# A change to a kernel

A Trainium2 kernel in raw Bass. Each change is traced through the code before it is run; then its result is given, and at the end why.

## The inputs

The reference program's inputs, by name, type and shape:

~~~text
L0_attn_X: float32 [4, 1024, 256]
L0_attn_Wq: float32 [256, 256]
L0_attn_Wk: float32 [256, 256]
L0_attn_Wv: float32 [256, 256]
L0_attn_Wo: float32 [256, 256]
L0_ffn_SU_ug: float32 [256]
L0_ffn_SU_dp: float32 [1024]
L0_ffn_Wscale_ug: float32 [2048]
L0_ffn_Wscale_dp: float32 [256]
L0_ffn_W_up: float32 [1024, 256]
L0_ffn_W_gate: float32 [1024, 256]
L0_ffn_W_down: float32 [256, 1024]
~~~

## The kernel

This version passes the check below. Parts that the changes do not touch are left out, as marked.

~~~python
import concourse.bass as bass
from concourse import mybir
from contextlib import ExitStack
F32 = mybir.dt.float32
F32R = mybir.dt.float32r
BF16 = mybir.dt.bfloat16
ALU = mybir.AluOpType
ACT = mybir.ActivationFunctionType
AX = mybir.AxisListType
P = 128
B, T, D, H, DH = (4, 1024, 256, 16, 16)
INTER = 1024
SCALE = DH ** (-0.5)
EPS = 1e-05
CH = 512
NTOK = B * T
NCHUNK = NTOK // CH
QC = T // CH
TPC = CH // P
DC = D // P
# ... lines 21 to 23 left out
NG = H // HG
NU = B * NG
# ... lines 26 to 34 left out
LAST = NCHUNK - 1
# ... lines 36 to 42 left out
STEPS = [(0, (0,)), (0, (1,)), (0, (2, 3))] + [(1, (j,)) for j in range(6)] + [(1, (6, 7))]
NS = len(STEPS)
C0_STEPS = sum(c == 0 for c, _ in STEPS)
first = lambda c, j: max(0, P * j - CH * c)
diagonal = lambda s: P * STEPS[s][1][0] >= CH * STEPS[s][0]
NDIAG = sum(diagonal(s) for s in range(NS))
DIAG_TO = [sum(diagonal(x) for x in range(s + 1)) for s in range(NS)]
def key_blocks(s):
    c, js = STEPS[s]
    at = 0
    for j in js:
        yield j, at, first(c, j), CH - first(c, j)
        at += CH - first(c, j)
WIDTH = [sum(b[3] for b in key_blocks(s)) for s in range(NS)]
nth_step = lambda u, s: NS * u + s
# ... lines 58 to 108 left out
NR = NS // 2
NROUND = NR * (NU + 1)
ROUND_TILES = 4
steps_at = lambda z: (z // NR - 1, 2 * (z % NR)) if z >= NR else None
tiles_at = lambda z: [(z // NR, ROUND_TILES * (z % NR) + k) for k in range(ROUND_TILES)] if z < NR * NU else []
round_of = lambda u, s: NR * (u + 1) + s // 2
PV_BANK = 7
LATE_HALVES = ((PV_BANK, slice(0, CH // 2)), (5, slice(CH // 2, CH)))
END = round_of(NU - 1, 0)
FIN = ((LAST - 1, slice(0, CH)), (LAST, slice(0, CH // 2)), (LAST, slice(CH // 2, CH)))
CHAIN = [{'load': -3, 'recip': -2, 'keep': -1, 'spread': 0, 'scale': 1, 'high': 2, 'low': 2, 'more': 3, 'piece': 5,
          'sum': 5, 'out': 6},
         {'load': 5, 'recip': 6, 'keep': 7, 'spread': 8, 'scale': 9, 'high': 10, 'low': 10, 'more': 11, 'piece': 12,
# ... lines 122 to 127 left out
for what, later in (('load', -2), ('recip', -1), ('keep', -1), ('spread', 0), ('scale', 1), ('high', 2), ('low', 2)):
    chain_at[END + later, what] = LAST - 1
for what, later in (('load', 1), ('recip', 1), ('keep', 2), ('spread', 2), ('scale', 2), ('high', 3), ('low', 3)):
# ... lines 131 to 133 left out
at = lambda z, what: chain_at.get((z, what))
# ... lines 135 to 141 left out
jobs_at = [[] for _ in range(NROUND)]
for v in range(NU):
    jobs_at[NR * v + 2].append(('rows', v, 0))
    jobs_at[NR * v + NR].append(('rows', v, 1))
for (z, what), ch in chain_at.items():
    if what == 'piece':
        jobs_at[z] += [('piece', ch, o) for o in range(DC)]
jobs_at[END + 2].append(('divide', LAST - 1, 0))
for o in range(DC):
    jobs_at[END + 3 + o].append(('piece', LAST - 1, o))
for z in range(NROUND):
    left = slots_at(z) - sum(j[0] == 'piece' for j in jobs_at[z])
# ... lines 154 to 160 left out
for z in range(NROUND - 1):
# ... lines 162 to 166 left out
job_round = {j: z for z in range(NROUND) for j in jobs_at[z]}
# ... lines 168 to 174 left out
    for bank in banks:
        holder[bank] = what
kept_open = False
for z in range(NROUND):
    if z == END + 2:
        give(('late heads', NU - 1, QC - 1), (LATE_HALVES[1][0],))
# ... lines 181 to 191 left out
    spare = [0, 1] if tiles else [4, KEPT] if z < NROUND - 1 else [KEPT, 4]
    ends_kept = kept_open or any(j[0] == 'down' for j in jobs)
    for m, j in enumerate(jobs):
# ... lines 195 to 197 left out
        if turn_of(j) not in bank_of:
            if j[0] == 'down' or (j[:2] != ('piece', LAST - 1) and (m == 0 or (not now and m == 3)) and not ends_kept):
# ... lines 200 to 217 left out
for o in range(DC):
    bank_of['piece', LAST, o, 1] = PAIR_A[o]
    give(('piece', LAST, o, 1), (PAIR_A[o],))
    bank_of['piece', LAST, o, 2] = LATE_HALVES[o][0]
# ... lines 222 to 228 left out
        sem = lambda name: ctx.enter_context(nc.semaphore(name))
# ... lines 230 to 263 left out
    for which, dst, lead, tail in ((0, q, DH, 0), (1, k, 0, IMAGES)):
# ... lines 265 to 320 left out
def hidden_low(pool, sh, n, ib):
    m = nth_hid(n, ib)
    pool.wait_ge(sh.hh_ok, m + 1)
    pool.tensor_tensor(sh.hid_lo[:, ib, :], sh.a_sb[:, m % NA, :], sh.hid_hi[:, ib, :].bitcast(F32),
                       op=ALU.subtract).then_inc(sh.hl_ok, 1)
# ... lines 326 to 328 left out
def first_block(nc, ps, io, scr, sh):
# ... lines 330 to 332 left out
    with ctx:
        sb = lambda name, shape, dt=F32: ctx.enter_context(nc.sbuf_tensor(name, shape, dt))
        sem = lambda name: ctx.enter_context(nc.semaphore(name))
# ... lines 336 to 436 left out
        def _(pool):
# ... lines 438 to 443 left out
            def rotate(c, which):
                pool.wait_ge(turned, 2 * c + which + 1)
                r = rot[which]
                pool.tensor_tensor(r[:, 0, 0, :], r[:, 0, 0, :], r[:, 0, 1, :], op=ALU.subtract)
                pool.tensor_tensor(r[:, 1, 0, :], r[:, 1, 0, :], r[:, 1, 1, :], op=ALU.add).then_inc(rot_ok[which], 1)
            def queries_low(c):
                pool.wait_ge(kind_hi_ok[0], c + 1)
                pool.wait_ge(rot_ok[0], c + 1)
                pool.tensor_tensor(kinds[0][:, 2:4, :], rot[0][:, :, 0, :], kinds[0][:, 0:2, :].bitcast(F32),
                                   op=ALU.subtract).then_inc(kind_lo_ok[0], 1)
            def fold_down(stage):
# ... lines 455 to 460 left out
                for o, op in ((0, ALU.add), (1, ALU.subtract)):
# ... lines 462 to 612 left out
        def _(act):
# ... lines 614 to 621 left out
            def take_xh(c):
# ... lines 623 to 629 left out
                act.copy(xh[c % 2][:, :, :], ps[:, bank:bank + 2, :]).then_inc(xh_ok, 1)
            def kinds_high(c, which):
# ... lines 632 to 634 left out
                act.copy(kinds[which][:, 0:2, :], rot[which][:, :, 0, :]).then_inc(kind_hi_ok[which], 1)
            def take_v(c, n):
# ... lines 637 to 639 left out
                act.copy(v_st[:, n], ps[:, pair_at['V', c] + n, :].rearrange(
# ... lines 641 to 660 left out
            act.copy(wqkv_hi[:, :, 0:2 * D], wqkv[:, :, 0:2 * D]).then_inc(wq_hi, 1)
# ... lines 662 to 666 left out
            act.copy(wqkv_hi[:, :, 2 * D:], wqkv[:, :, 2 * D:]).then_inc(wq_hi, 1)
            ups = lambda k, place: [j for j in jobs_in(k, place) if j[0] == 'up']
            def hidden_high(n, ib):
# ... lines 670 to 672 left out
                act.copy(sh.hid_hi[:, ib, :], sh.a_sb[:, nth_hid(n, ib) % NA, :]).then_inc(sh.hh_ok, 1)
# ... lines 674 to 705 left out
        def _(dve):
# ... lines 707 to 722 left out
            def take_xl(c):
                bank = pair_at['X', c]
                dve.wait_ge(xh_ok, c + 1)
                dve.tensor_tensor(xl[c % 2][:, :, :], ps[:, bank:bank + 2, :], xh[c % 2][:, :, :].bitcast(F32),
                                  op=ALU.subtract).then_inc(xl_ok, 1)
# ... lines 728 to 738 left out
            def kinds_low(c, which):
                dve.wait_ge(kind_hi_ok[which], c + 1)
                dve.tensor_tensor(kinds[which][:, 2:4, :], rot[which][:, :, 0, :], kinds[which][:, 0:2, :].bitcast(F32),
                                  op=ALU.subtract).then_inc(kind_lo_ok[which], 1)
            def fold_down_last():
                dve.wait_ge(d_fold, 2)
                src, dst = (wd[:, i].rearrange('p (a two b) n -> p a two b n', two=2, b=4) for i in range(2))
                for o, op in ((0, ALU.add), (1, ALU.subtract)):
                    last = dve.tensor_tensor(dst[:, :, o], src[:, :, 0], src[:, :, 1], op=op)
                last.then_inc(d_fold, 1)
            def weights_low(i):
                bank = pair_at['W', i]
                dve.wait_ge(w_hi, i + 1)
                if i < NUG:
                    for o in range(DC):
                        cols = slice(UG_PARTS[i] * PART, (UG_PARTS[i] + 1) * PART)
                        last = dve.scalar_tensor_tensor(sh.wug_lo[:, o, cols], ps[:, bank + o, :], su_ug_s[:, o:o + 1],
                                                        sh.wug_hi[:, o, cols].bitcast(F32), ALU.mult, ALU.subtract)
                else:
                    for k in range(4):
                        ib = 4 * (i - NUG) + k
                        last = dve.scalar_tensor_tensor(sh.wd_lo[:, ib, :], ps[:, bank + k // 2, k % 2 * D:(k % 2 + 1) * D],
                                                        su_dp_s[:, ib:ib + 1], sh.wd_hi[:, ib, :].bitcast(F32),
                                                        ALU.mult, ALU.subtract)
                last.then_inc(w_lo, 1)
            def weights_rest(part):
                cols = slice(0, 2 * D) if part == 0 else slice(2 * D, 3 * D)
                dve.wait_ge(wq_hi, part + 1)
                dve.tensor_tensor(wqkv_lo[:, :, cols], wqkv[:, :, cols], wqkv_hi[:, :, cols].bitcast(F32),
                                  op=ALU.subtract).then_inc(wq_ok, 1)
# ... lines 769 to 811 left out
def second_block(nc, ps, io, scr, sh):
# ... lines 813 to 816 left out
    with ctx:
        sb = lambda name, shape, dt=F32: ctx.enter_context(nc.sbuf_tensor(name, shape, dt))
        sem = lambda name: ctx.enter_context(nc.semaphore(name))
# ... lines 820 to 829 left out
        o_raw = [sb(f'o_raw{c}', [P, CH]) for c in range(QC)]
# ... lines 831 to 836 left out
        o_lo = sb('o_lo', [P, DC, CH], F32R)
        res = sb('res', [P, DC, CH])
        wo = res[:, :, 0:D]
        wo_end = res[:, 0, D:2 * D]
        end_hi = sb('end_hi', [P, D], F32R)
        end_lo = sb('end_lo', [P, D], F32R)
        to_rows = sb('to_rows', [P, P])
        fin_hi, fin_lo = (q_s[0][:, half, :, :] for half in range(2))
        late = lambda m: sh.late[:, DC * m:DC * (m + 1), :]
        weights_low = sh.wug_lo[:, :, :].rearrange('p d (s n) -> p (d s) n', n=CH)
        spread_of = lambda ch: late(2) if ch == LAST else spread[:, :, :]
        heads_of = lambda ch: late(3) if ch == LAST else late(4) if ch == LAST - 1 else o_in[:, :, :]
        high_of = lambda ch: weights_low[:, DC:2 * DC, :] if ch == LAST else o_hi[:, :, :]
        low_of = lambda ch: weights_low[:, 2 * DC:3 * DC, :] if ch == LAST else o_lo[:, :, :]
        rest = sh.late[:, 0:2 * DC, :].rearrange('p (s o) n -> p s o n', s=2)
        gate_of = lambda ch, o: (sh.y_sb[:, o, :] if ch == LAST else rest[:, 0, o, :] if ch == LAST - 1
                                 else spread[:, o, :])
        x_of = lambda ch, o: (rest[:, 1, o, :] if ch == LAST
                              else x_sb[:, 2 * o:2 * o + 2, :].rearrange('p t d -> p (t d)') if ch == LAST - 1
                              else o_in[:, o, :])
        res_of = lambda ch, o: spread[:, o, :] if ch == LAST else res[:, o, :]
        parts_of = lambda ch: ([(slice(0, P), slice(0, DC))] if ch < LAST - 1
                               else [(slice(0, rows_of(ch, o)), slice(o, o + 1)) for o in range(DC)])
        ones_set, wo_in, wo_high, wo_ok = (sem('ones1_set'), sem('wo_in'), sem('wo_high'), sem('wo_ok'))
        row_in = [[sem(f'row_in{c}{i}') for i in range(2)] for c in range(QC)]
        tile_ok, tile_read, high_ok, mt_ok, shift_ok = (
            sem('tile_ok'), sem('tile_read'), sem('high_ok'), sem('mt_ok'), sem('shift_ok'))
        scored, exp_ok, cut, pv_ok, o_taken = (
            sem('scored'), sem('exp_ok'), sem('cut'), sem('pv_ok'), sem('o_taken'))
        v_in, v_set = (sem('v_in'), sem('v_set'))
        o_out = [[sem(f'o_out{c}{i}') for i in range(2)] for c in range(QC)]
        x_in, xn_ok, xt_ok, xh_ok, xl_ok = (sem('xb_in'), sem('xbn_ok'), sem('xbt_ok'), sem('xbh_ok'), sem('xbl_ok'))
        sums_in, heads_in, spread_in, more_in, inv_out = (
            [sem(f'{name}{i}') for i in range(2)] for name in ('sums_in', 'heads_in', 'spread_in', 'more_in', 'inv_out'))
        inv_ok, scaled, high, low = (sem('inv_ok'), sem('scaled'), sem('o_high'), sem('o_low'))
        piece_ok, gated_ok, res_ok = (sem('piece_ok'), sem('gated_ok'), sem('res_ok'))
        res_out = [sem(f'res_out{o}') for o in range(DC)]
        zero_ok, end_in, rows_ok, rest_in = (sem('zero_ok'), sem('end_in'), sem('rows_ok'), sem('rest_in'))
        sums_ok, inverted, divided, fin_high, fin_low = (
            sem('sums_ok'), sem('inverted'), sem('divided'), sem('fin_high'), sem('fin_low'))
        last_ok = [sem(f'last_ok{i}') for i in range(2)]
        block = ctx.enter_context(nc.Block())
        pair_round = lambda n, ib: max(job_round.get((kind, n, ib), -1) for kind in ('gate', 'up'))
        ups = lambda z: [j for j in jobs_at[z] if j[0] in ('gate', 'up') and z == pair_round(*j[1:])
                         and (j[0] == 'up' or ('up', *j[1:]) not in jobs_at[z])] if z >= 0 else [
                             j for j in jobs_in(LAST, PLACES - 1) if j[0] == 'up']
        nth_x = lambda n: n - NEARLY - 1
        def heads_stored(eng, u, c):
            b, g = divmod(u, NG)
            eng.wait_ge(o_out[c][b % 2], 16 * (NG * (b // 2) + g + 1))
        end_bank = lambda m, o: bank_of['piece', LAST, o, m] if m else bank_of['piece', LAST - 1, o]
        def add_last_x(eng, m, o):
            cols = FIN[m][1]
            eng.wait_ge(gated_ok, DC * (LAST + m - 1) + o + 1)
            eng.wait_ge(rest_in, 48)
            eng.tensor_tensor(res_of(LAST, o)[:, cols], res_of(LAST, o)[:, cols], x_of(LAST, o)[:, cols],
                              op=ALU.add).then_inc(last_ok[m - 1], 1)
        @block.sync
        def _(eng):
            def load_unit(v, half):
                if v >= 2:
                    eng.wait_ge(scored, NPAIR * nth_step(v - 2, 6 if half == 0 else NS - 1) + NPAIR)
                load_qk(eng, scr, q_s[v % 2], k_s[v % 2], v, half, sh.qk_in[v % 2][half])
            def load_v(v):
                if v:
                    eng.wait_ge(v_set, v)
                b, g = divmod(v, NG)
                eng.dma_start(v_raw[:, :, :], scr['v'][b, g]).then_inc(v_in, 16)
            def load_rows(v, c):
                eng.wait_ge(shift_ok, QC * v + c + 1)
# ... lines 907 to 911 left out
            def store_heads(u, c):
                b, g = divmod(u, NG)
                eng.wait_ge(o_taken, QC * u + c + 1)
                eng.dma_start(scr['heads'][QC * b + c, g], o_raw[c][:, :]).then_inc(o_out[c][b % 2], 16)
# ... lines 916 to 919 left out
            def load_heads(ch):
                b, c = divmod(ch, QC)
                n = groups_of(ch)
                heads_stored(eng, NG * b + n - 1, c)
# ... lines 924 to 957 left out
            def load_more(ch):
                eng.wait_ge(scaled, ch + 1)
                eng.wait_ge(low, ch + 1)
# ... lines 961 to 967 left out
            def store_last(m, o):
                eng.wait_ge(last_ok[m - 1], o + 1)
                cols = FIN[m][1]
# ... lines 971 to 975 left out
            for z in range(NROUND):
# ... lines 977 to 981 left out
                if r == 0 and 2 <= v < NU:
                    load_unit(v, 1)
                if r == 1:
                    if 2 <= v < NU:
                        store_heads(v - 2, 1)
                    if v < NU:
# ... lines 988 to 995 left out
                if r == 2 and 1 <= v < NU:
                    store_heads(v - 1, 0)
                for n in range(NEARLY, LAST):
                    for o in range(DC):
                        if z == job_round.get(('down', n, o, QUARTERS - 1), NROUND) + 1:
# ... lines 1001 to 1003 left out
                if at(z, 'load') is not None:
                    load_heads(at(z, 'load'))
                if at(z, 'keep') is not None:
                    keep_inverse(at(z, 'keep'))
                if at(z, 'spread') is not None and z != END:
                    spread_inverse(at(z, 'spread'))
                if at(z, 'more') is not None:
                    load_more(at(z, 'more'))
                if at(z, 'out') is not None:
                    for o in range(DC):
                        store_out(at(z, 'out'), o)
                if r == 0 and v >= 1:
                    load_rows(v - 1, 1)
                if z == END:
                    spread_inverse(LAST - 1)
                    store_heads(NU - 2, 1)
                if r == 3 and v < NU:
                    load_rows(v, 0)
                    if 2 <= v + 1 < NU:
# ... lines 1023 to 1034 left out
        def _(pool):
# ... lines 1036 to 1051 left out
            def take_values(v):
                pool.wait_ge(v_in, 16 * (v + 1))
                if v >= 2:
                    pool.wait_ge(pv_ok, NS * (v - 1))
# ... lines 1056 to 1064 left out
            def low_part(ch):
                pool.wait_ge(high, ch + 1)
                pool.wait_ge(scaled, ch + 1)
                for rows, o in parts_of(ch):
                    last = pool.tensor_tensor(low_of(ch)[rows, o], heads_of(ch)[rows, o],
                                              high_of(ch)[rows, o].bitcast(F32), op=ALU.subtract)
                last.then_inc(low, 1)
# ... lines 1072 to 1074 left out
                    pool.wait_ge(rest_in, 48)
                else:
                    pool.wait_ge(more_in[ch % 2], 32 * (ch // 2 + 1))
                pool.tensor_tensor(res[:, o, :], res[:, o, :], x_of(ch, o), op=ALU.add).then_inc(res_ok, 1)
            def constants():
                pool.memset(q_s[1][:, :, :, :].bitcast(F32), 0.0)
                pool.memset(k_s[1][:, :, :, :].bitcast(F32), 1.0).then_inc(ones_set, 1)
                for i in range(2):
                    pool.memset(v_ones[i][:, :, :, :], 1.0)
                for which in range(2):
                    pool.wait_ge(sh.qk_out[which], 16 * 4 * NCHUNK)
                pool.memset(wo_end, 0.0).then_inc(zero_ok, 1)
                of_head = sh.ident[:, :].rearrange('p (h r) -> p h r', r=VW)[:, :, DH:DH + 1]
                pool.tensor_copy(to_rows[:, :].rearrange('p (h r) -> p h r', r=VW),
                                 of_head.to_broadcast([P, HG, VW])).then_inc(rows_ok, 1)
            for z in range(NROUND):
                v, r = divmod(z, NR)
                now = steps_at(z)
                if now:
                    for p in range(NPAIR):
                        cut_ahead(*now, p)
                for j in ups(z - 1):
                    hidden(pool, sh, *j[1:])
                    if z - 1 >= NR - 1:
                        hidden_high(*j[1:])
                if now:
                    cut_ahead(now[0], now[1] + 1, 0)
                for j in ups(z - 1):
                    hidden_low(pool, sh, *j[1:])
                if z == 0:
                    constants()
                if now:
# ... lines 1107 to 1113 stand in the diff
                if at(z, 'sum') is not None:
                    for o in range(DC):
# ... lines 1116 to 1121 stand in the diff
        def _(pe):
            def wait_banks(what):
                for kind, n, m, *p in before_of[what]:
                    if kind == 'scores':
                        pe.wait_ge(exp_ok, NPAIR * nth_step(n, m) + p[0] + 1)
                    elif kind == 'tile':
                        pe.wait_ge(tile_read, nth_tile(n, m) + 1)
                    elif kind == 'turn':
                        pe.wait_ge(xl_ok, DC * nth_x(n) + m + 1)
                    elif kind == 'gate':
                        pe.wait_ge(sh.a_ok, nth_hid(n, m) + 1)
                    elif kind == 'up':
                        pe.wait_ge(sh.u_ok, nth_hid(n, m) + 1)
                    elif kind == 'down':
                        pe.wait_ge(sh.y_ok, DC * n + m + 1)
                    elif kind == 'piece':
                        pe.wait_ge(gated_ok, DC * n + m + 1)
                    elif kind == 'divide':
                        pe.wait_ge(divided, n - LAST + 2)
                    else:
                        pe.wait_ge(shift_ok, QC * n + m + 1)
            def max_tile(v, k):
                i, part, w, pairs = TILES[k]
                banks = pair_of['tile', v, k]
                q, keys = (q_s[v % 2], k_s[v % 2])
                if k in (0, LOW_TILES):
                    pe.wait_ge(sh.qk_in[v % 2][int(k > 0)], 16 * QK_LOADS * (v // 2 + 1))
                wait_banks(('tile', v, k))
                masked = len(pairs) == 2
                for n, p in enumerate(pairs):
                    for e in range(2):
                        rows = slice(SLOT * e, SLOT * e + ROWS)
# ... lines 1154 to 1165 left out
            def scores(u, s, p):
                c, js = STEPS[s]
                banks = pair_of['scores', u, s, p]
                if p == 0 and s in (0, C0_STEPS):
# ... lines 1170 to 1178 left out
            def weigh(u, s):
# ... lines 1180 to 1185 left out
                if js[0] == 0 and QC * u + c:
                    pe.wait_ge(o_taken, QC * u + c)
                in_halves = u == NU - 1 and c == QC - 1
                if in_halves and js[0] == 0:
                    wait_banks(('late heads', u, c))
                for j, col, q0, w in key_blocks(s):
                    for bank, queries in LATE_HALVES if in_halves else ((PV_BANK, slice(0, CH)),):
                        lo = max(q0, queries.start)
                        ends = min(TPC * c + queries.stop // P, TB) - 1
                        for h in range(HG if lo < queries.stop else 0):
                            last = pe.matmul(ps[VW * h:VW * (h + 1), bank, lo:queries.stop], v_ones[u % 2][:, j, h, :],
                                             probs[:, nth_step(u, s) % 2, h // 2, h % 2,
                                                   col + lo - q0:col + queries.stop - q0],
                                             start=j == 0, stop=j == ends)
                last.then_inc(pv_ok, 1)
# ... lines 1201 to 1204 left out
                else:
                    pe.wait_ge(high_ok, v + 1)
                m = mx[:, v % 2, 0] if c == 0 else mx_high[:, v % 2]
                pe.transpose(ps[0:TPC * HG, bank_of['rows', v, c], 0:P], m.rearrange('p h t -> p (h t)'),
                             sh.ident[:, :]).then_inc(mt_ok, 1)
            def turn_x(n, d):
                wait_banks(('turn', n, d))
                pe.wait_ge(xn_ok, TPC * (nth_x(n) + 1))
                for t in range(TPC):
                    last = pe.transpose(ps[:, bank_of['turn', n, d], t * P:(t + 1) * P], x_sb[:, t, d * P:(d + 1) * P],
                                        sh.ident[:, :])
                last.then_inc(xt_ok, 1)
            def piece(ch, o, m=0):
                turn, queries = (('piece', ch, o, m), FIN[m][1]) if ch == LAST else (('piece', ch, o), slice(0, CH))
                if m < 2:
                    wait_banks(turn)
                else:
                    pe.wait_ge(o_taken, QC * (NU - 1) + m + 1)
                pe.wait_ge(high, ch + 1)
                pe.wait_ge(low, ch + 1)
                if ch == 0:
                    pe.wait_ge(wo_ok, 1)
                cols = slice(o * P, (o + 1) * P)
                whole = groups_of(ch) == NG
                terms = [(w, a, d) for d in range(DC)
                         for w, a in ((wo_hi, high_of(ch)), (wo_lo, high_of(ch)), (wo_hi, low_of(ch)))]
                for n, (w, a, d) in enumerate(terms):
                    rows = slice(0, rows_of(ch, d))
                    last = pe.matmul(ps[:, bank_of[turn], queries], w[rows, d, cols], a[rows, d, queries], start=n == 0,
                                     stop=whole and n == len(terms) - 1)
                if whole:
                    last.then_inc(piece_ok, 1)
            def end_piece(m, o):
                pe.wait_ge(fin_high, m + 1)
                pe.wait_ge(fin_low, m + 1)
                ch, queries = FIN[m]
                c = ch % QC
                cols = slice(o * P, (o + 1) * P)
                terms = ((end_hi, fin_hi), (end_lo, fin_hi), (end_hi, fin_lo))
                for n, (w, a) in enumerate(terms):
                    last = pe.matmul(ps[:, end_bank(m, o), queries], w[:, cols], a[:, c, queries], start=False,
                                     stop=n == len(terms) - 1)
                last.then_inc(piece_ok, 1)
            def sums_to_rows(m):
                ch, queries = FIN[m]
                wait_banks(('divide', ch, m))
                pe.wait_ge(o_taken, QC * (NU - 1) + m + 1)
                pe.wait_ge(rows_ok, 1)
                pe.matmul(ps[:, bank_of['divide', ch, m], queries], to_rows[:, :], o_raw[ch % QC][:, queries], start=True,
                          stop=True).then_inc(sums_ok, 1)
            def job(j):
                kind, n, m = turn_of(j)
                if kind == 'rows':
                    rows_up(n, m)
                elif kind == 'turn':
                    turn_x(n, m)
                elif kind == 'piece':
                    piece(n, m)
                elif kind == 'divide':
                    sums_to_rows(0)
                elif kind == 'down':
                    if j[3] == 0:
                        wait_banks(turn_of(j))
                    ffn_down(pe, ps, sh, bank_of[turn_of(j)], n, m, j[3])
                else:
                    wait_banks(j)
                    if m == 0 and nth_x(n) >= 0:
                        pe.wait_ge(xh_ok, DC * (nth_x(n) + 1))
                        pe.wait_ge(xl_ok, DC * (nth_x(n) + 1))
                    ffn_features(pe, ps, sh, bank_of[j], m, INTER if kind == 'gate' else 0,
                                 sh.gate_ok if kind == 'gate' else sh.up_ok)
            for z in range(NROUND):
                now, tiles = (steps_at(z), tiles_at(z))
                if now:
                    u, s = now
                    scores(u, s, 0)
                if tiles:
                    max_tile(*tiles[0])
                if now:
                    scores(u, s, 1)
                    if s:
                        weigh(u, s - 1)
                    elif u:
                        weigh(u - 1, NS - 1)
                for t in tiles[1:2]:
                    max_tile(*t)
                if now:
                    scores(u, s + 1, 0)
                    if not tiles:
# ... lines 1294 to 1299 stand in the diff
                            max_tile(*t)
                    job(j)
                if now and tiles:
                    scores(u, s + 1, 1)
                    for t in tiles[3:]:
# ... lines 1305 to 1322 stand in the diff
                w = WIDTH[s]
                n = nth_step(u, s)
                act.wait_ge(scored, NPAIR * n + p + 1)
                if n >= 2:
                    act.wait_ge(pv_ok, n - 1)
                bank = pair_of['scores', u, s, p][0]
                act.activation(probs[:, n % 2, p, :, 0:w], ps[:, bank:bank + 2, 0:w], ACT.Exp,
                               scale=SCALE).then_inc(exp_ok, 1)
            def take_shift(v, c):
                act.wait_ge(mt_ok, QC * v + c + 1)
                if v >= 2:
                    act.wait_ge(row_in[c][v % 2], 32 * (v // 2))
                act.mul(shift[:, v % 2, c, :], ps[0:TPC * HG, bank_of['rows', v, c], 0:P], -1.0).then_inc(shift_ok, 1)
            def normalise(n, t):
                if t == 0:
                    act.wait_ge(x_in, 16 * (nth_x(n) + 1))
                act.activation(x_sb[:, t, :], x_sb[:, t, :], ACT.Identity, bias=sh.shift_x[:, FFN_ORDER[n], t:t + 1],
                               scale=sh.rstd[:, FFN_ORDER[n], t:t + 1]).then_inc(xn_ok, 1)
            def normalise_at(z):
                for n in range(NEARLY + 1, NCHUNK):
                    for t in range(TPC):
                        if z == max(1, job_round['turn', n, 0] - TPC + t):
                            normalise(n, t)
            def take_xh(n, d):
                act.wait_ge(xt_ok, DC * nth_x(n) + d + 1)
                act.wait_ge(sh.gate_ok, IB * n)
                act.wait_ge(sh.up_ok, IB * n)
                act.copy(sh.xh[:, d, :], ps[:, bank_of['turn', n, d], :]).then_inc(xh_ok, 1)
# ... lines 1351 to 1359 stand in the diff
                    heads_stored(act, u - 1, c)
                act.copy(o_raw[c][:, :], ps[:, PV_BANK, :]).then_inc(o_taken, 1)
            def high_part(ch):
                act.wait_ge(scaled, ch + 1)
                act.copy(high_of(ch), heads_of(ch)).then_inc(high, 1)
            def end_high(m):
                ch, queries = FIN[m]
                act.wait_ge(divided, m + 1)
                act.copy(fin_hi[:, ch % QC, queries], o_raw[ch % QC][:, queries]).then_inc(fin_high, 1)
            def job(j):
                kind, n, m = turn_of(j)
                if kind == 'rows':
                    take_shift(n, m)
                elif kind == 'turn':
                    take_xh(n, m)
                elif kind == 'gate':
                    gate_tanh(act, ps, sh, bank_of[j], n, m)
                elif kind == 'up':
                    take_up(act, ps, sh, bank_of[j], n, m)
                elif kind == 'down' and ends_turn(j):
                    outer_tanh(act, ps, sh, bank_of['down', n, m], n, m)
            for z in range(NROUND):
                u, r = (z // NR - 1, z % NR)
                now = steps_at(z)
                if now and r == 2 and u < NU - 1:
                    take_heads(u, 0)
                if now:
                    for p in range(NPAIR):
                        exponentials(*now, p)
                if r == 0 and u >= 1:
                    take_heads(u - 1, 1)
                if at(z, 'high') is not None and at(z, 'high') < LAST - 1:
                    high_part(at(z, 'high'))
                if z < NR:
                    normalise_at(z)
                if z < NR:
                    for j in ups(z - 1):
                        hidden_high(*j[1:])
                if now:
                    exponentials(now[0], now[1] + 1, 0)
                for j in jobs_at[z]:
                    job(j)
                if now:
                    exponentials(now[0], now[1] + 1, 1)
                if z == NR - 1:
                    act.wait_ge(wo_in, 16)
                    act.copy(wo_hi[:, :, :], wo)
                    act.wait_ge(end_in, 16 * HG)
# ... lines 1408 to 1414 stand in the diff
        def _(dve):
            def read_tile(v, k):
                i, part, w, pairs = TILES[k]
                banks = pair_of['tile', v, k]
                kind = 0 if i < TPC else 1 + part
                if k == 0 and v >= 2:
                    dve.wait_ge(mt_ok, QC * (v - 1))
                dve.wait_ge(tile_ok, nth_tile(v, k) + 1)
                if part == i // TPC and len(pairs) == 1:
                    for e in range(2):
                        h = NPAIR * e + pairs[0]
                        part_of = ps[:, banks[e], 0:w]
                        last = dve.tensor_tensor_reduce(part_of, part_of, sh.tri[:, CH - w:CH], 1.0, LOWEST,
                                                        ALU.add, ALU.max, mx[:, v % 2, kind, h, i % TPC:i % TPC + 1])
                else:
                    n = len(pairs)
                    out = mx[:, v % 2, kind, :, i % TPC].rearrange('p (e x) -> p e x', e=2)
                    last = dve.tensor_reduce(out[:, :, pairs[0]:pairs[0] + n],
                                             ps[:, banks[0]:banks[0] + 2, 0:n * w].rearrange('p e (x k) -> p e x k', x=n),
                                             axis=AX.X, op=ALU.max)
                last.then_inc(tile_read, 1)
                if k == NT - 1:
                    dve.wait_ge(tile_read, nth_tile(v, k) + 1)
                    dve.tensor_tensor(mx_high[:, v % 2], mx[:, v % 2, 1], mx[:, v % 2, 2],
                                      op=ALU.max).then_inc(high_ok, 1)
            def take_xl(n, d):
                dve.wait_ge(xh_ok, DC * nth_x(n) + d + 1)
                dve.tensor_tensor(sh.xl[:, d, :], ps[:, bank_of['turn', n, d], :], sh.xh[:, d, :].bitcast(F32),
                                  op=ALU.subtract).then_inc(xl_ok, 1)
            def invert(ch):
                dve.wait_ge(sums_in[ch % 2], 16 * (ch // 2 + 1))
                if ch >= 2:
# ... lines 1447 to 1449 left out
            def gate_piece(ch, o):
# ... lines 1451 to 1455 left out
                if ch:
                    dve.wait_ge(res_out[o], 16 * ch)
                dve.scalar_tensor_tensor(res_of(ch, o), ps[:, bank_of['piece', ch, o], :], sh.half_down[:, o:o + 1],
                                         gate_of(ch, o), ALU.mult, ALU.mult).then_inc(gated_ok, 1)
            def gate_last(m, o):
                cols = FIN[m][1]
                dve.wait_ge(piece_ok, DC * (LAST + m - 1) + o + 1)
                dve.wait_ge(rest_in, 48)
                dve.wait_ge(sh.y_ok, DC * NCHUNK)
                dve.scalar_tensor_tensor(res_of(LAST, o)[:, cols], ps[:, end_bank(m, o), cols],
                                         sh.half_down[:, o:o + 1], gate_of(LAST, o)[:, cols], ALU.mult,
                                         ALU.mult).then_inc(gated_ok, 1)
            def scale_heads(ch):
                dve.wait_ge(heads_in[ch % 2], 16 * DC * (ch // 2 + 1))
                dve.wait_ge(spread_in[ch % 2], 16 * DC * (ch // 2 + 1))
                for rows, o in parts_of(ch):
                    last = dve.tensor_tensor(heads_of(ch)[rows, o], heads_of(ch)[rows, o], spread_of(ch)[rows, o],
                                             op=ALU.mult)
                last.then_inc(scaled, 1)
            def high_part(ch):
                dve.wait_ge(scaled, ch + 1)
                if ch == LAST - 1:
                    dve.wait_ge(piece_ok, DC * ch)
                for rows, o in parts_of(ch):
                    last = dve.tensor_copy(high_of(ch)[rows, o], heads_of(ch)[rows, o])
                last.then_inc(high, 1)
            def low_part(ch):
                dve.wait_ge(low, ch)
                dve.wait_ge(high, ch + 1)
                dve.wait_ge(scaled, ch + 1)
                for rows, o in parts_of(ch):
# ... lines 1487 to 1497 stand in the diff
                dve.wait_ge(sums_ok, m + 1)
                dve.reciprocal(of_rows, of_rows).then_inc(inverted, 1)
                dve.wait_ge(inverted, m + 1)
                heads = o_raw[ch % QC][:, queries]
                dve.tensor_tensor(heads, heads, of_rows, op=ALU.mult).then_inc(divided, 1)
            def end_high(m):
                ch, queries = FIN[m]
                dve.wait_ge(divided, m + 1)
                dve.tensor_copy(fin_hi[:, ch % QC, queries], o_raw[ch % QC][:, queries]).then_inc(fin_high, 1)
            def end_low(m):
                ch, queries = FIN[m]
                dve.wait_ge(fin_high, m + 1)
                dve.wait_ge(divided, m + 1)
                dve.tensor_tensor(fin_lo[:, ch % QC, queries], o_raw[ch % QC][:, queries],
                                  fin_hi[:, ch % QC, queries].bitcast(F32), op=ALU.subtract).then_inc(fin_low, 1)
            def job(j):
                kind, n, m = turn_of(j)
                if kind == 'turn':
                    take_xl(n, m)
                elif kind == 'gate':
                    gated_part(dve, ps, sh, bank_of[j], n, m)
                elif kind == 'down' and ends_turn(j):
                    outer_gate(dve, ps, sh, bank_of['down', n, m], n, m)
                elif kind == 'piece' and n < LAST - 1:
                    gate_piece(n, m)
                elif kind == 'divide':
                    divide(0)
            for z in range(NROUND):
                tiles = tiles_at(z)
                jobs = jobs_at[z]
                ahead = 3 if steps_at(z) else 2
                early = len(jobs) if steps_at(z) else len(jobs) // 2
# ... lines 1530 to 1538 stand in the diff
                    read_tile(*t)
                for j in jobs[early:]:
                    job(j)
                if z == NR - 1:
                    dve.wait_ge(wo_high, 1)
                    dve.tensor_tensor(wo_lo[:, :, :], wo, wo_hi[:, :, :].bitcast(F32), op=ALU.subtract)
                    dve.tensor_tensor(end_lo[:, :], wo_end, end_hi[:, :].bitcast(F32), op=ALU.subtract).then_inc(wo_ok, 1)
                if at(z, 'recip') is not None and at(z, 'recip') < LAST:
                    invert(at(z, 'recip'))
                if z == END + 3:
                    end_high(0)
                    end_low(0)
# ... lines 1551 to 1562 stand in the diff
                    gate_last(m, o)
            for o in range(DC):
                add_last_x(dve, 2, o)
def build(nc, io):
    scr = {
        'qk': nc.dram_tensor('scr_qk', (2, B, QC, IMAGES, NG, 2, NPAIR, CH), F32).ap(),
        'v': nc.dram_tensor('scr_v', (B, NG, P, TB, HG * DH), F32).ap(),
        'gate': nc.dram_tensor('scr_gate', (NCHUNK, DC, P, CH), F32).ap(),
        'heads': nc.dram_tensor('scr_heads', (NCHUNK, NG, P, CH), F32).ap(),
        'inv': nc.dram_tensor('scr_inv', (NCHUNK, H, CH), F32).ap(),
    }
    with nc.psum_tensor('ps', [P, 8, CH], F32) as ps:
        with ExitStack() as ctx:
            sh = Shared(nc, ctx)
            first_block(nc, ps, io, scr, sh)
            second_block(nc, ps, io, scr, sh)
def kernel(L0_attn_X, L0_attn_Wq, L0_attn_Wk, L0_attn_Wv, L0_attn_Wo, L0_ffn_SU_ug, L0_ffn_SU_dp, L0_ffn_Wscale_ug,
           L0_ffn_Wscale_dp, L0_ffn_W_up, L0_ffn_W_gate, L0_ffn_W_down):
    import numpy as np
    import concourse.bacc as bacc
    from concourse.bass_utils import run_bass_kernel_spmd
    lay = lambda a: np.ascontiguousarray(np.asarray(a))
    columns = lambda v: lay(np.asarray(v).reshape(-1, P).T)
    x = lay(L0_attn_X).reshape(NTOK, D)
    had = np.ones((1, 1), np.float32)
    while had.shape[0] < P:
        had = np.block([[had, had], [had, -had]])
    theta = np.float32(10000.0) ** (np.float32(-2.0) * np.arange(DH // 2, dtype=np.float32) / np.float32(DH))
    angles = np.arange(T, dtype=np.float32)[:, None] * theta[None, :].astype(np.float32)
    cos, sin = (np.tile(f(angles).astype(np.float32).T, (H, 1)) for f in (np.cos, np.sin))
    order = np.arange(P).reshape(NG, NPAIR, 2, DH // 2).transpose(3, 0, 2, 1).ravel()
# ... lines 1594 to 1614 left out
~~~

## The check

Each version is built for the chip and then run in the instruction-level simulator with its race detector on. The run must end, and the outputs must be finite and agree with the reference within bounds. A version can fail by a data race, a semaphore race, a deadlock, NaN or inf, wrong values, a read of memory that it has not written, or a refusal by the build. The simulator fills memory that was never written with NaN and refuses most reads of bytes that still belong to an earlier tile. The race detector takes semaphore waits and drains, with what follows from them, as order. Queue order serves between TensorE's matmuls and transposes, except in the row-tile case below; on another engine it does not order a compute instruction's write after an earlier compute instruction's read, whatever the distance. It also counts as data races, when nothing orders them, two engines on one PSUM bank and 32-partition quadrant, reads included; two matmuls from different row tiles of one tiling mode into one bank and quadrant; and two Pool instructions in which different Q7 cores both read or both write the same 16 partitions, the cores being counted from each operand's start partition. A wait on an engine's compute instruction covers its earlier compute instructions. Most reads of SBUF or PSUM bytes last written under another tensor's name are refused, padding included.

## Change 1, to the kernel above

~~~diff
--- before.py
+++ after.py
@@ -1107,7 +1107,7 @@
                     cut_ahead(now[0], now[1] + 1, 1)
                 if r == 2 and v < NU:
                     take_values(v)
-                if at(z, 'low') is not None and at(z, 'low') < LAST:
+                if at(z, 'low') is not None and at(z, 'low') < LAST - 1:
                     low_part(at(z, 'low'))
                 if at(z, 'scale') is not None and at(z, 'scale') < LAST:
                     scale_heads(at(z, 'scale'))
@@ -1116,6 +1116,10 @@
                         add_x(at(z, 'sum'), o)
             for o in range(DC):
                 add_x(LAST - 1, o)
+            pool.wait_ge(fin_high, 2)
+            pool.wait_ge(divided, 2)
+            pool.tensor_tensor(fin_lo[:, LAST % QC, FIN[1][1]], o_raw[LAST % QC][:, FIN[1][1]],
+                               fin_hi[:, LAST % QC, FIN[1][1]].bitcast(F32), op=ALU.subtract).then_inc(fin_low, 1)
             for o in range(DC):
                 add_last_x(pool, 1, o)
         @block.tensor
@@ -1294,6 +1298,8 @@
                         scores(u, s + 1, 1)
                     for t in tiles[2:3]:
                         max_tile(*t)
+                if z == NROUND - 1:
+                    end_piece(0, 0)
                 for m, j in enumerate(jobs_at[z]):
                     if not now and m == len(jobs_at[z]) // 2:
                         for t in tiles[2:]:
@@ -1305,18 +1311,18 @@
                         max_tile(*t)
                 if now:
                     weigh(u, s)
-            for o in range(DC):
-                end_piece(0, o)
+            end_piece(0, 1)
             sums_to_rows(1)
             weigh(NU - 1, NS - 1)
             piece(LAST, 0, 1)
             sums_to_rows(2)
             piece(LAST, 1, 1)
+            piece(LAST, 0, 2)
             for o in range(DC):
-                piece(LAST, o, 2)
-            for m in (1, 2):
-                for o in range(DC):
-                    end_piece(m, o)
+                end_piece(1, o)
+            piece(LAST, 1, 2)
+            for o in range(DC):
+                end_piece(2, o)
         @block.scalar
         def _(act):
             def exponentials(u, s, p):
@@ -1351,9 +1357,12 @@
             def hidden_high(n, ib):
                 wait_hidden(act, sh, n, ib)
                 act.copy(sh.hid_hi[:, ib, :], sh.a_sb[:, nth_hid(n, ib) % NA, :]).then_inc(sh.hh_ok, 1)
-            def take_last_heads():
-                act.wait_ge(pv_ok, NS * NU)
-                act.copy(o_raw[1][:, FIN[2][1]], ps[:, LATE_HALVES[1][0], FIN[2][1]]).then_inc(o_taken, 1)
+            def take_last_heads(m):
+                act.wait_ge(pv_ok, NS * NU - 2 + m)
+                bank, queries = LATE_HALVES[m - 1]
+                if m == 1:
+                    heads_stored(act, NU - 2, 1)
+                act.copy(o_raw[1][:, queries], ps[:, bank, queries]).then_inc(o_taken, 1)
             def take_heads(u, c):
                 act.wait_ge(pv_ok, NS * u + (C0_STEPS if c == 0 else NS))
                 if u:
@@ -1408,7 +1417,8 @@
                     act.copy(end_hi[:, :], wo_end).then_inc(wo_high, 1)
                 if z >= NR:
                     normalise_at(z)
-            take_last_heads()
+            for m in (1, 2):
+                take_last_heads(m)
             for m in (1, 2):
                 end_high(m)
         @block.vector
@@ -1487,11 +1497,10 @@
                     last = dve.tensor_tensor(low_of(ch)[rows, o], heads_of(ch)[rows, o],
                                              high_of(ch)[rows, o].bitcast(F32), op=ALU.subtract)
                 last.then_inc(low, 1)
-            def take_heads(m):
-                ch, queries = FIN[m]
-                dve.wait_ge(pv_ok, NS * (NU - 1) + (C0_STEPS if m == 0 else NS - 1))
-                heads_stored(dve, NU - 2, ch % QC)
-                dve.tensor_copy(o_raw[ch % QC][:, queries], ps[:, PV_BANK, queries]).then_inc(o_taken, 1)
+            def take_heads():
+                dve.wait_ge(pv_ok, NS * (NU - 1) + C0_STEPS)
+                heads_stored(dve, NU - 2, 0)
+                dve.tensor_copy(o_raw[0][:, :], ps[:, PV_BANK, :]).then_inc(o_taken, 1)
             def divide(m):
                 ch, queries = FIN[m]
                 of_rows = ps[:, bank_of['divide', ch, m], queries]
@@ -1530,9 +1539,10 @@
                 for t in tiles[:ahead]:
                     read_tile(*t)
                 if z == END + 2:
-                    take_heads(0)
+                    take_heads()
+                    high_part(LAST - 1)
                     invert(LAST)
-                    high_part(LAST - 1)
+                    low_part(LAST - 1)
                 for j in jobs[:early]:
                     job(j)
                 for t in tiles[ahead:]:
@@ -1551,12 +1561,10 @@
                     scale_heads(LAST)
                     high_part(LAST)
                     low_part(LAST)
-            take_heads(1)
             for o in range(DC):
                 gate_piece(LAST - 1, o)
             divide(1)
             divide(2)
-            end_low(1)
             end_low(2)
             for m in (1, 2):
                 for o in range(DC):
~~~

### Trace

1. The diff in order.
- Pool `low_part` now stops below LAST-1 (`low`, `o_lo`).
- Pool gains the m=1 low half: reads `o_raw[1]` and `fin_hi`, writes `fin_lo[:, 1, 0:256]`, increments `fin_low`.
- PE: `end_piece(0, 0)` moves ahead of the jobs of the last round, and `end_piece(0, 1)` stays behind.
- PE tail: `piece(LAST, 0, 2)`, both `end_piece(1, o)`, `piece(LAST, 1, 2)`, both `end_piece(2, o)`.
- ACT `take_last_heads(m)` for m=1,2: banks 7 and 5, `o_raw[1]`, `o_taken`.
- DVE `take_heads()` handles only c=0. At END+2 the order is `take_heads`, `high_part(6)`, `invert(7)`, `low_part(6)`.
- DVE tail loses `take_heads(1)` and `end_low(1)`.

2. Constants: NCHUNK=8, LAST=7, QC=2, NS=10, NR=5. With NG=2 (the o_raw height of 128 rows and VW=DH layout fit HG=8), NU=8, NROUND=45 and END=40. The last round, 44, is END+4.

3. Does `low` remain ordered when DVE increments it for chunk 6? Pool makes increments 1 to 6 (chunks 0 to 5). DVE's `low_part(6)` opens with `dve.wait_ge(low, ch)`, hence low>=6, then high>=7 and scaled>=7. DVE makes the 7th and 8th. PE `piece(6, ...)` waits low>=7, and only DVE's increment gives that. The buffer `o_lo` was last read by PE's piece of chunk 5; `high_part(6)` on the same engine waited `piece_ok` >= DC*6=12, which covers it. It closes.

4. Can the new DVE order at END+2 stick? `invert(7)` waits `sums_in[1]` >= 64, fed by the sync load at END+1. `high_part(6)` needs `scaled` >= 7, made by Pool at END+1. The printed `low` stage is END+2. No printed cycle appears.

5. Is `take_last_heads(1)` safe in bank 7? It waits pv_ok >= 80-2+1=79, the weigh of s=8. For the first half, `ends = min(4 + 2, 8) - 1` = 5, and block 5 is step (1,(5,)), s=8. The last weigh (s=9) has blocks 6 and 7; block 6 starts at query 768-512=256, so `lo < queries.stop` is 256<256, false, in bank 7. PE therefore writes only bank 5 there. The later writer of bank 7, `piece(LAST, 0, 2)`, waits o_taken >= 14+2+1=17. No two engines meet in the bank.

6. Is `o_taken` now mixed between engines? ACT makes 14 up to u=6. DVE makes the 15th after pv_ok>=73, and the weigh with `js[0] == 0` waited o_taken>=14 first. ACT makes the 16th after pv_ok>=79; the weigh that begins c=1 waited o_taken>=15. ACT makes the 17th after pv_ok>=80. Each value has one possible source. The overwritten `o_raw[1]` was stored by DMA: `heads_stored(act, 6, 1)` waits `o_out[1][1]` >= 16*(2+0+1)=48, and the m=2 copy follows that wait on ACT. This holds.

7. Does the early `end_piece(0, 0)` hang or hit an unstarted group? `piece(6, 0)` is a job of END+3=43, so its `start` matmul precedes in PE order. The wait is fin_high>=1 and fin_low>=1, from DVE's `end_high(0)` and `end_low(0)` at END+3. Those need `divide(0)`, fed by PE's `sums_to_rows(0)` at END+2, before. No cycle. `piece_ok` goes 13, 14 for m=0, then 15, 16, then 17, 18; `gate_last(1, 0)` waits 2*(7+1-1)+1=15. The counts agree with the new PE order.

8. Who increments `fin_low`? DVE `end_low(0)` is the first. Pool's new instruction ends `.then_inc(fin_low, 1)`. DVE `end_low(2)` ends the same way. PE waits `fin_low, m + 1`: 1, 2, 3. Value 1: Pool waits divided>=2, whose increment is DVE's `divide(1)`, later in DVE's queue than `end_low(0)`; a wait covers earlier instructions, so the first value has one source.

9. Value 2: is `end_low(2)` ordered after Pool's increment? Its waits are `fin_high` >= 3 and `divided` >= 3. The third fin_high is ACT's `end_high(2)`, which waits only divided>=3. The third divided is `divide(2)`, which waits sums_ok>=3 from PE `sums_to_rows(2)`. That matmul waits o_taken>=17 and rows_ok, and stands in PE's queue before any `end_piece(1, o)`. None of these waits concerns Pool's new subtraction. DVE's `gate_piece(6, o)` also does not wait for it.

10. In the other direction, Pool's waits fin_high>=2 and divided>=2 do not stop DVE from going first. Pool first has to perform two `add_x(LAST - 1, o)` of 512 columns, released by gated_ok from DVE's `gate_piece(6, ...)`; DVE goes on to `divide(1)`, `divide(2)` and `end_low(2)` meanwhile. So with fin_low at 1, either Pool (m=1) or DVE (m=2) may supply the 2 that `end_piece(1, 0)` waits for.

11. What follows? PE may then read `fin_lo[:, 1, 0:256]` as moving operand while Pool has not written it. Before the change both increments came from DVE in its order, so the count named a particular half. The Trainium skill's architecture overview says engines run in parallel and meet only through semaphores, so no hidden order joins Pool and DVE. The neighbour `last_ok[m - 1]` is separate per half, and so is free of this.

12. Remaining places: Pool's operands are SBUF float32 and `fin_lo`, legal for GpSimd. `fin_hi` for m=1 is written by ACT before fin_high reaches 2: `end_high(0)` precedes `divide(1)` on DVE, and ACT waits divided>=2. Old q_s[0] contents had been read by PE before the sums that lead to divided 2. `piece(LAST, 1, 2)` in bank 5 waits o_taken>=17. Nothing else opens.

13. Weighing: buffers, banks and counts of `low`, `o_taken` and `piece_ok` hold. The wait fin_low>=2 can be met by two unordered increments from different engines, structurally on every schedule; the unprotected read of `fin_lo` is its consequence. The forecast is a semaphore race on `fin_low`, with a data race on `fin_lo` as the nearest alternative.

Verdict before the run: it fails with a semaphore race (chance of passing: 4 in 100).

### Result

The version failed with a semaphore race.

~~~text
SemaphoreRace: DVE (I-11326) increments semaphore 221:fin_low from 2 to 3 and is not ordered after PE (I-8774)'s wait for it >= 2, which can be met by Pool (I-3987) (incremented it to 2) and also by this update: on hardware the wait may pass after either.
~~~

## Trying a fix

Steps 9 and 10 found this: DVE I-11326 is `end_low(2)`, Pool I-3987 the new `fin_low` increment, and PE I-8774 the wait in `end_piece(1, 0)`. The repair must place DVE's third increment behind Pool's second; only DVE's tail lacks that order.

~~~diff
--- before.py
+++ after.py
@@ -1566,4 +1566,5 @@
             divide(1)
             divide(2)
+            dve.wait_ge(fin_low, 2)
             end_low(2)
             for m in (1, 2):
~~~

DVE now passes only after Pool's increment, so value 2 means Pool's half, and the third increment follows those PE counted. Pool needs `gate_piece(6, o)`, `divide(1)` and ACT's `end_high(1)`, all fed before the new wait, so no printed cycle appears. The `rest_in` wait in `add_x` rests partly on left-out lines. A hidden race from the reordered PE tail or the moved copies is the remaining risk, and a modest one. Chance of passing: 88 in 100.

The patched version passed the check.

The run confirms that the added wait clears the race and brings no deadlock; the patched version was not run on a chip. It cures the fault: DVE's last increment now follows Pool's. It gives up the overlap of `end_low(2)` with Pool's subtraction; the `gate_last(1, o)` calls behind it need Pool's half in any case. Placing `end_low(2)` behind the `gate_last(1, o)` calls, whose `piece_ok` waits follow PE's wait, is another place, not run. The try's "must" is too wide: one semaphore for each half, as `last_ok` has, would serve too. The forecast's need of `gate_piece(6, o)` also rests on left-out lines.

## Why change 1 failed

An increment that a wait did not count is safe when ordered after that wait, or after the increments it counted; the tools settle this. Before the change `end_low(1)` and `end_low(2)` stood on DVE in that order, so a count of 2 named the first late half. After it, the increment of `end_low(2)` is ordered after neither Pool's increment nor PE's wait.

A chip could be harmed: PE could read that half of `fin_lo` before Pool writes it. No run showed wrong sums from this.

The trace in hindsight. The forecast was right, and steps 9 and 10 decided it.

Step 2 is false from NG=2 on. `constants()` slices `DH:DH + 1` out of groups of VW columns, so VW exceeds DH=16. The 128 columns split into HG groups of VW, and `scores` and `exponentials` use p=0 and 1 only, so VW=32 and HG=4. Hence NG=4, NU=16, NROUND=85 and END=80; the last round, 84, is still END+4.

The counts of steps 5 to 7, 9 and 12 that rest on NU are false with it: pv_ok is 153, 159 and 160 rather than 73, 79 and 80, o_taken runs 30 to 33 rather than 14 to 17, `heads_stored(act, 14, 1)` waits for 112 rather than 48, and END+3 is 83. Their order arguments stand, and piece_ok 15 for `gate_last(1, 0)` is right.

Step 10 takes the release of `add_x` by `gated_ok` partly from left-out lines; the race needs neither that nor the value of HG.

The result settles the open choice between the semaphore and its consequence: the report names `fin_low`. The early read of `fin_lo` in step 11 is absent from the patched version, where the count of 2 that PE waits for has to include Pool's increment.

To carry over. When one of several increments of a shared counting semaphore moves to another engine, check for each waited value that every increment which the wait does not count is ordered after the increments it counts or after the wait itself, by following that increment's waits back.
